# A change to a kernel

A Trainium2 kernel in raw Bass. Each change is traced through the code before it is run; then its result is given, and at the end why.

## The inputs

From the reference program:

~~~python
kernel_name = 'mk_xattn_ffn_d2_seqx_r8_62f09e'
~~~

The reference program's inputs, by name, type and shape:

~~~text
x: float32 [16, 128, 256]
ctx_2048: float32 [16, 128, 256]
L0_xattn_w: float32 [256]
L0_xattn_u: float32 [256]
L0_ffn_gate_w: float32 [16, 256]
L0_ffn_w13: float32 [16, 352, 256]
L0_ffn_w2: float32 [16, 256, 176]
L0_ffn_sw13: float32 [704, 256]
L0_ffn_sw2: float32 [256, 352]
L1_ffn_weight: float32 [256, 256]
L1_ffn_scale: float32 [256]
~~~

## The kernel

This version passes the check below. Parts that the changes do not touch are left out, as marked.

~~~python
from contextlib import ExitStack
import concourse.bass as bass
from concourse import mybir
F32 = mybir.dt.float32
F32R = mybir.dt.float32r
F16 = mybir.dt.float16
ALU = mybir.AluOpType
ACT = mybir.ActivationFunctionType
AX_X = mybir.AxisListType.X
P = 128
BATCH, POS, FEAT = 16, 128, 256
HALF = FEAT // P
BB = 4
BLOCKS = BATCH // BB
# ... lines 15 to 19 left out
CH = POS // HEADS
PAIRS = HEADS // 2
STACK = 6 * CH
LN_EPS = 1e-5
BALL_EPS = 1e-7
MAX_NORM = 0.99
NEG = -1e38
CLAMP = 60.0
W_SCALE = 64.0
# ... lines 29 to 45 stand in the diff
    return [(n, slot - wkv_start(n)) for n in range(BLOCKS) if 0 <= slot - wkv_start(n) < SLOTS]
def route_parts():
    parts, landed, had = [], [], [0, 0, 0]
    for r in range(ROUTED * BLOCKS):
        j = r % ROUTED
        cuts = []
        row = j * P
        while row < (j + 1) * P:
            e = row // INNER
            end = min((e + 1) * INNER, (j + 1) * P)
            cuts.append((e, row - j * P, end - j * P))
            row = end
        had[r % 3] += len(cuts)
        parts.append(cuts)
        landed.append(16 * had[r % 3])
    return parts, landed
def bank_uses():
# ... lines 63 to 91 stand in the diff
    misc_no, score_no = bank_uses()
    score_of = {no: key for key, no in score_no.items()}
    parts, parts_in = route_parts()
    c_scratch = nc.dram_tensor("c_scratch", (2, EXPERTS, TOK), F32, kind="Internal").ap()
    q_scratch = nc.dram_tensor("q_scratch", (2, 2, P, FEAT), F32, kind="Internal").ap()
    m_scratch = nc.dram_tensor("m_scratch", (2, HEADS, FEAT), F32, kind="Internal").ap()
    with ExitStack() as ctx:
        def sb(name, shape, dt=F32):
            return ctx.enter_context(nc.sbuf_tensor(name, shape, dt))
        def bank(name):
            return ctx.enter_context(nc.psum_tensor(name, [P, 512], F32))
        w13_hi = sb("w13_hi", [P, TILES, 2, HALF, P], F16)
        w13_lo = sb("w13_lo", [P, TILES, 2, HALF, P], F16)
        w2_hi = sb("w2_hi", [P, TILES, FEAT], F16)
        w2_lo = sb("w2_lo", [P, TILES, FEAT], F16)
        gw = sb("gw", [P, HALF, EXPERTS])
        gw_hi = sb("gw_hi", [P, HALF, EXPERTS], F16)
        gw_lo = sb("gw_lo", [P, HALF, EXPERTS], F16)
        arena = sb("arena", [P, 9 * FEAT])
        stage = [arena[:, 3 * FEAT * i:3 * FEAT * (i + 1)] for i in range(3)]
        ysb = arena[:, 0:HALF * TOK].rearrange("p (h t) -> p h t", h=HALF)
        kraw = arena[0:STACK, 4 * FEAT:8 * FEAT].rearrange("p (a k) -> p a k", a=PAIRS)
        vb = arena[:, 8 * FEAT:9 * FEAT].rearrange("p (h t) -> p h t", h=HALF)
        eye_sb = sb("eye_sb", [P, P])
        wu = sb("wu", [P, HALF, 2])
        ffn_sb = sb("ffn_sb", [P, HALF, FEAT])
# ... lines 118 to 124 stand in the diff
        top = sb("top", [P, BB, POS + 1])
        num_s = sb("num_s", [P, BB, POS + 1])
        den_s = sb("den_s", [P, BB, POS + 1])
        keep = sb("keep", [P, BB, POS])
        take = sb("take", [P, BB, POS])
        now = sb("now", [P, BB, POS])
        take_v = sb("take_v", [P, BB, POS])
        now_v = sb("now_v", [P, BB, POS])
        yk = take_v
        stats = sb("stats", [P, BB, 6])
        mv = sb("mv", [P, BB, 2])
        ve = sb("ve", [P, BB])
        rstd = sb("rstd", [P, BB])
# ... lines 138 to 147 left out
        xT_hi = [sb(f"xT_hi{i}", [P, HALF, TOK], F16) for i in range(2)]
        xT_lo = [sb(f"xT_lo{i}", [P, HALF, TOK], F16) for i in range(2)]
# ... lines 150 to 152 left out
        h_hi = [sb(f"h_hi{i}", [P, TOK], F16) for i in range(2)]
        h_lo = [sb(f"h_lo{i}", [P, TOK], F16) for i in range(2)]
        stats3 = sb("stats3", [P, 6])
        mv3 = sb("mv3", [P, 2])
        ve3 = sb("ve3", [P, 1])
        rstd3 = sb("rstd3", [P, 1])
        q = sb("q", [P, FEAT])
        q_hi = sb("q_hi", [P, FEAT], F32R)
        q_lo = sb("q_lo", [P, FEAT], F32R)
        qz = [sb(f"qz{i}", [P, PAIRS, 2 * FEAT], F32R) for i in range(2)]
        ks = [sb(f"ks{i}", [P, PAIRS, FEAT], F32R) for i in range(2)]
        v_hi = sb("v_hi", [P, HALF, HEADS, CH + 1], F16)
        v_lo = sb("v_lo", [P, HALF, HEADS, CH + 1], F16)
# ... lines 166 to 173 stand in the diff
        mv4 = sb("mv4", [P, 2])
        ve4 = sb("ve4", [P, 1])
        rstd4 = sb("rstd4", [P, 1])
        x4n = sb("x4n", [P, FEAT])
        x4T = sb("x4T", [P, HALF, POS])
        fo = sb("fo", [P, FEAT])
        sc = sb("sc", [P, 12])
        gate_ps, up_ps = bank("gate_ps"), bank("up_ps")
        y_ps = [bank("y_ps0"), bank("y_ps1")]
# ... lines 183 to 192 left out
        x_in = sem("x_in")
# ... lines 194 to 200 left out
        exps_ready = sem("exps_ready")
        vs_ready = sem("vs_ready")
        yk_ready = sem("yk_ready")
# ... lines 204 to 219 left out
        pr_hi_ready = sem("pr_hi_ready")
# ... lines 221 to 248 left out
        av_done = sem("av_done")
# ... lines 250 to 252 left out
        misc_written = sem("misc_written")
# ... lines 254 to 259 left out
        stored = sem("stored")
# ... lines 261 to 264 left out
        N_CONSTS = 2
        N_SET = 12
        block = ctx.enter_context(nc.Block())
        @block.sync
        def _(sp):
            def load_const(dst, src):
                sp.dma_start(dst, src).then_inc(consts_in, 16)
            sp.dma_start(wu[:, :, :], decay_bonus).then_inc(early_in, 16)
# ... lines 273 to 283 stand in the diff
                for h in range(HALF):
                    sp.dma_start(vT[:, h, :, :], ctx_feat[BB * n:BB * n + BB, h * P:(h + 1) * P, :].rearrange("b p t -> p b t")).then_inc(v_in, 16)
                if n == 0:
                    load_const(ffn_sb[:, :, :], ffn_w)
                    load_const(ffn_s[:, :], ffn_scale.partition_broadcast(P))
# ... lines 289 to 295 stand in the diff
                    if n >= 2:
                        for i in range(3):
                            last = max(r for r in range(ROUTED * (n - 1)) if r % 3 == i)
                            sp.wait_ge(route_in[i], parts_in[last])
                    sp.dma_start(c_scratch[n % 2], cT[:, :]).then_inc(route_out, 16)
            def route(slot):
                t = (slot + 3) // 3
                n, j = t // TILES, t % TILES
                if slot % 3 == 0 and 0 <= t < TILES * BLOCKS and j < ROUTED:
# ... lines 305 to 321 left out
            def attention(m, a):
# ... lines 323 to 339 left out
                    sp.dma_start(q_scratch[i, 0], q_hi[:, :].bitcast(F32)).then_inc(q_out[i], 16)
                    sp.wait_ge(q_lo_ready, m + 1)
                    sp.dma_start(q_scratch[i, 1], q_lo[:, :].bitcast(F32)).then_inc(q_out[i], 16)
                if a == 4:
                    sp.wait_ge(q_out[i], 32 * (m // 2 + 1))
                    if m >= 2:
                        sp.wait_ge(score_written, score_no[("exp", m - 2, 7)])
                    for row, part, head, col in ((0, 0, 0, 0), (16, 1, 0, 0), (64, 0, 0, 0),
# ... lines 348 to 354 stand in the diff
                    sp.dma_start(m_scratch[i], shift[:, :].bitcast(F32)).then_inc(shift_out, 16)
                    sp.wait_ge(shift_out, 16 * (m + 1))
                    for half in range(2):
                        sp.dma_start(qz[i][STACK + half:STACK + half + 1, :, half * FEAT:(half + 1) * FEAT].bitcast(F32),
# ... lines 359 to 365 stand in the diff
                for m, a in attn_steps(slot):
                    attention(m, a)
                for n, w in wkv_steps(slot):
                    wkv(n, w)
            sp.wait_ge(stored, 16 * BATCH)
        @block.gpsimd
        def _(pool):
            nc.gpsimd.memset(neg_half[:, :], -0.5).then_inc(consts_set, 1)
# ... lines 374 to 383 left out
            def norm_scale(var_ready, no, dst, src, width, rstd_ready):
                pool.wait_ge(var_ready, no)
                nc.gpsimd.tensor_tensor(dst, src, neg_half[:, 0:width], ALU.pow).then_inc(rstd_ready, 1)
            def moe(slot):
                t, r = slot // 3, slot % 3
                if r == 2 and 0 <= t < TILES * BLOCKS:
# ... lines 390 to 397 left out
                    nc.gpsimd.tensor_tensor(w2_lo[:, j, :], stage[j % 3][:, 2 * FEAT:3 * FEAT], w2_hi[:, j, :],
                                            ALU.subtract).then_inc(w2_lo_ready, 1)
            def attention(m, a):
                i = m % 2
                if a == 0:
                    norm_scale(var3_ready, m + 1, rstd3[:, :], ve3[:, :], 1, rstd3_ready)
                if a == 1:
                    pool.wait_ge(q_hi_ready, m + 1)
# ... lines 406 to 447 stand in the diff
            for slot in range(FIRST_SLOT, LAST_SLOT + 1):
                moe(slot)
                weights(slot)
                for m, a in attn_steps(slot):
                    attention(m, a)
                for n, w in wkv_steps(slot):
                    wkv(n, w)
        @block.scalar
        def _(act):
            def moe(slot):
                t, r = slot // 3, slot % 3
                if 0 <= t < TILES * BLOCKS:
# ... lines 460 to 464 left out
                    if r == 2:
# ... lines 466 to 468 left out
                        nc.scalar.activation(h_hi[t % 2][:, :], hb[t % 2][:, :], ACT.Copy).then_inc(h_hi_ready, 1)
                n = slot // SLOTS - 1
                if 0 <= n < BLOCKS and slot % SLOTS == 2:
# ... lines 472 to 474 left out
                    for c in range(HALF):
                        nc.scalar.activation(ysb[:, c, :], y_ps[c][:, :], ACT.Copy,
                                             scale=1.0 / (H_SCALE * W_SCALE)).then_inc(y_copied, 1)
            def weights(slot):
                if slot % 3 == 0 and 0 <= slot // 3 + 3 < TILES:
                    j = slot // 3 + 3
                    act.wait_ge(stage_in[j % 3], 16 * (j // 3 + 1))
                    nc.scalar.activation(w13_hi[:, j, :, :, :].rearrange("p a b c -> p (a b c)"),
                                         stage[j % 3][:, 0:2 * FEAT], ACT.Copy, scale=W_SCALE).then_inc(w13_hi_ready, 1)
                    act.wait_ge(w13_lo_ready, j + 1)
                    nc.scalar.activation(w2_hi[:, j, :], stage[j % 3][:, 2 * FEAT:3 * FEAT], ACT.Copy).then_inc(w2_hi_ready, 1)
            def attention(m, a):
                i = m % 2
                if a == 1:
                    act.wait_ge(q_ready, m + 1)
                    if m >= 1:
                        act.wait_ge(q_out[(m - 1) % 2], 32 * ((m - 1) // 2 + 1))
                    nc.scalar.activation(q_hi[:, :], q[:, :], ACT.Copy).then_inc(q_hi_ready, 1)
                if a == 2:
                    act.wait_ge(kraw_in, 16 * (m + 1))
# ... lines 495 to 538 stand in the diff
                        nc.scalar.activation(keep[:, :, :], keep[:, :, :], ACT.Exp, bias=wu[:, h, 0:1]).then_inc(exps_ready, 1)
# ... lines 540 to 554 stand in the diff
                    nc.scalar.activation(cT[:, :], misc_ps[0:EXPERTS, :], ACT.Copy).then_inc(misc_read, 1)
            act.wait_ge(early_in, 16 * N_EARLY)
            nc.scalar.activation(gw_hi[:, :, :], gw[:, :, :], ACT.Copy, scale=W_SCALE).then_inc(gate_w_hi, 1)
            for slot in range(FIRST_SLOT, LAST_SLOT + 1):
                moe(slot)
                weights(slot)
                for m, a in attn_steps(slot):
                    attention(m, a)
# ... lines 563 to 565 left out
        def _(dve):
# ... lines 567 to 571 left out
            def norm_stats(xs, st, mean_var, var_eps, var_ready):
                for b, xb in enumerate(xs):
                    ins = nc.vector.bn_stats(st[b], xb)
                link(ins)
                for b in range(len(xs)):
                    ins = nc.vector.bn_aggr(mean_var[b], st[b])
                link(ins)
                nc.vector.tensor_scalar(var_eps[0], var_eps[1], LN_EPS, None, ALU.add).then_inc(var_ready, 1)
            def moe(slot):
                t, r = slot // 3, slot % 3
                if 0 <= t < TILES * BLOCKS:
# ... lines 583 to 595 left out
                        if t >= 2:
                            dve.wait_ge(h_lo_ready, t - 1)
                        if j < ROUTED:
                            nc.vector.tensor_tensor(hb[t % 2][:, :], t1[:, :], up_ps[:, :], ALU.mult).then_inc(h_ready, 1)
                        else:
                            nc.vector.scalar_tensor_tensor(hb[t % 2][:, :], t1[:, :], ROUTE_SCALE, up_ps[:, :], ALU.mult,
                                                           ALU.mult).then_inc(h_ready, 1)
                n = slot // SLOTS - 1
# ... lines 604 to 610 stand in the diff
            def weights(slot):
                if slot % 3 == 0 and 0 <= slot // 3 + 3 < TILES:
                    j = slot // 3 + 3
                    dve.wait_ge(stage_in[j % 3], 16 * (j // 3 + 1))
                    part = stage[j % 3][:, 2 * FEAT:3 * FEAT]
                    nc.vector.tensor_scalar(part, part, W_SCALE, None, ALU.mult)
                    dve.wait_ge(w13_hi_ready, j + 1)
                    nc.vector.scalar_tensor_tensor(w13_lo[:, j, :, :, :].rearrange("p a b c -> p (a b c)"),
                                                   stage[j % 3][:, 0:2 * FEAT], W_SCALE,
# ... lines 620 to 626 stand in the diff
                    dve.wait_ge(rstd3_ready, m + 1)
                    if m >= 1:
                        dve.wait_ge(q_lo_ready, m)
                    nc.vector.tensor_scalar(q[:, :], xb, mv3[:, 0:1], rstd3[:, 0:1], ALU.subtract, ALU.mult).then_inc(q_ready, 1)
                if a == 3:
# ... lines 632 to 662 stand in the diff
                    nc.vector.tensor_tensor(fo[:, :], misc_ps[:, 0:FEAT], ffn_s[:, :], ALU.mult).then_inc(misc_read, 1)
# ... lines 664 to 676 stand in the diff
                    link(nc.vector.tensor_scalar(sc[:, 8:9], sc[:, 7:8], BALL_EPS, None, ALU.max))
                    link(nc.vector.reciprocal(sc[:, 9:10], sc[:, 8:9]))
                    link(nc.vector.tensor_scalar(sc[:, 10:11], sc[:, 9:10], MAX_NORM, 1.0, ALU.mult, ALU.min))
# ... lines 680 to 692 stand in the diff
                if w == 0:
                    dve.wait_ge(x_in, 16 * (n + 1))
                    block_norm(n, 0)
                if w == 1:
                    if n >= 1:
                        dve.wait_ge(misc_written, misc_no[("x2", n - 1, 1)])
# ... lines 699 to 706 stand in the diff
                        dve.wait_ge(misc_read, misc_no[("k", n, h)])
                        for b in range(BB):
                            ins = nc.vector.tensor_tensor_scan(top[:, b, 1:POS + 1], wu[:, h, 0:1].to_broadcast([P, POS]),
# ... lines 710 to 775 stand in the diff
                    link(nc.vector.tensor_reduce(small[:, 2, :], route[:, :, :], AX_X, ALU.add))
                    link(nc.vector.tensor_scalar(small[:, 2, :], small[:, 2, :], 1e-20, None, ALU.add))
                    link(nc.vector.reciprocal(small[:, 3, :], small[:, 2, :]))
                    link(nc.vector.tensor_scalar(small[:, 3, :], small[:, 3, :], ROUTE_SCALE, None, ALU.mult))
                    nc.vector.tensor_tensor(route[:, :, :], route[:, :, :],
                                            small[:, 3, :].unsqueeze(2).to_broadcast([P, BB, EXPERTS]), ALU.mult).then_inc(route_set, 1)
            for i in range(2):
                nc.vector.memset(ks[i][STACK:P, :, :].bitcast(F32), 1.0).then_inc(consts_set, 1)
# ... lines 784 to 786 left out
            for slot in range(FIRST_SLOT, LAST_SLOT + 1):
# ... lines 788 to 794 left out
        def _(pe):
            def misc_free(key):
                if misc_no[key] > 1:
                    pe.wait_ge(misc_read, misc_no[key] - 1)
# ... lines 799 to 810 left out
            def down(t):
# ... lines 812 to 817 left out
                for c in range(HALF):
                    cols = slice(c * P, (c + 1) * P)
                    nc.tensor.matmul(y_ps[c][:, :], w2_hi[:, j, cols], h_hi[t % 2][:, :], start=(j == 0), stop=False)
                    nc.tensor.matmul(y_ps[c][:, :], w2_lo[:, j, cols], h_hi[t % 2][:, :], start=False, stop=False)
                    ins = nc.tensor.matmul(y_ps[c][:, :], w2_hi[:, j, cols], h_lo[t % 2][:, :], start=False,
                                           stop=(j == TILES - 1))
                ins.then_inc(y_done, 1)
            def moe(slot):
                t, r = slot // 3, slot % 3
                n, j = t // TILES, t % TILES
                if 0 <= t < TILES * BLOCKS:
                    if r == 0:
                        if j == 0:
                            pe.wait_ge(misc_read, misc_no[("x2", n, 1)])
# ... lines 832 to 840 left out
                if r == 2 and 0 <= t - 1 < TILES * BLOCKS:
                    down(t - 1)
                b = slot // SLOTS - 1
                if 0 <= b < BLOCKS and slot % SLOTS == 4:
                    pe.wait_ge(y_copied, 2 * (b + 1))
                    for bb in range(BB):
                        for c in range(HALF):
                            col = (bb % 2) * FEAT + c * P
                            ins = nc.tensor.transpose(y_ps[bb // 2][:, col:col + P], ysb[:, c, bb * P:(bb + 1) * P], eye_sb[:, :])
# ... lines 850 to 857 stand in the diff
                        pe.wait_ge(ks_ready, m + 1)
                    score_free(("max", m, v))
                    for half in range(2):
                        col = half * FEAT + tt * P
# ... lines 862 to 883 stand in the diff
                        if m >= 1:
                            pe.wait_ge(att_ready, m)
                    pe.wait_ge(pr_lo_ready, 8 * m + e + 1)
                    for half in range(2):
                        h = p + PAIRS * half
                        for tt in range(HALF):
                            cols = slice(half * FEAT + tt * P, half * FEAT + (tt + 1) * P)
# ... lines 891 to 912 stand in the diff
                        ins = nc.tensor.matmul(misc_ps[:, 0:FEAT], x4T[:, h, :], ffn_sb[:, h, :], start=(h == 0), stop=(h == HALF - 1))
# ... lines 914 to 938 stand in the diff
                    for b in range(BB):
                        for k in range(HALF):
                            tok = slice(b * P, (b + 1) * P)
                            for xt, wt in ((xT_hi, gw_hi), (xT_lo, gw_hi), (xT_hi, gw_lo)):
                                ins = nc.tensor.matmul(misc_ps[:, b * EXPERTS:(b + 1) * EXPERTS], xt[i][:, k, tok], wt[:, k, :],
# ... lines 944 to 950 stand in the diff
                        ins = nc.tensor.transpose(misc_ps[0:EXPERTS, b * P:(b + 1) * P], route[:, b, :], eye_sb[:, :])
                    ins.then_inc(misc_written, 1)
            pe.wait_ge(early_in, 16 * N_EARLY)
            pe.wait_ge(consts_in, 16 * N_CONSTS)
            pe.wait_ge(consts_set, N_SET)
            for slot in range(FIRST_SLOT, LAST_SLOT + 1):
                moe(slot)
                for m, a in attn_steps(slot):
# ... lines 959 to 999 left out
~~~

## The check

Each version is built for the chip and then run in the instruction-level simulator with its race detector on. The run must end, and the outputs must be finite and agree with the reference within bounds. A version can fail by a data race, a semaphore race, a deadlock, NaN or inf, wrong values, a read of memory that it has not written, or a refusal by the build. The simulator fills memory that was never written with NaN and refuses most reads of bytes that still belong to an earlier tile.

## Change 1, to the kernel above

~~~diff
--- before.py
+++ after.py
@@ -29,17 +29,21 @@
 H_SCALE = 8.0
 ROUTE_SCALE = H_SCALE * 0.5 / (W_SCALE * W_SCALE)
 SLOTS = 3 * TILES
-WKV_START = 23 - SLOTS
-WKV_HALF = 13
-ATTN_GAP = 18
+WKV_START = 6 - SLOTS
+K_TURN, HALVES, HALF_GAP, Y_TURN = 3, 6, 16, 18
+X2_NORM, X2_TURN, GATE, TOP, ROUTE = 42, 46, 51, 53, 60
+ATTN_GAP, ATTN_LAST_GAP = 18, 18
+MAXIMA, SHIFT, EXPS, VALUES, VALUES_OUT, ATT_TURN, X4_TURN, FFN = 8, 17, 22, 25, 34, 35, 39, 41
+V_SPLIT = 16
 FIRST_SLOT = WKV_START
-ATTN_LAST = 38
+ATTN_LAST = FFN + 6
 ROUTED = EXPERTS * INNER // P
-LAST_SLOT = SLOTS * BLOCKS + 5 + ATTN_GAP * (BB - 1) + ATTN_LAST
+LAST_SLOT = SLOTS * BLOCKS + 5 + ATTN_LAST_GAP * (BB - 1) + ATTN_LAST
 def wkv_start(n):
     return WKV_START + SLOTS * n
 def attn_start(m):
-    return SLOTS * (m // BB + 1) + 5 + ATTN_GAP * (m % BB)
+    gap = ATTN_LAST_GAP if m // BB == BLOCKS - 1 else ATTN_GAP
+    return SLOTS * (m // BB + 1) + 5 + gap * (m % BB)
 def attn_steps(slot):
     return [(m, slot - attn_start(m)) for m in range(BATCH) if 0 <= slot - attn_start(m) <= ATTN_LAST]
 def wkv_steps(slot):
@@ -63,29 +67,29 @@
     misc, score = {}, {}
     for slot in range(FIRST_SLOT, LAST_SLOT + 1):
         for m, a in attn_steps(slot):
-            if 6 <= a < 14:
-                score[("max", m, a - 6)] = len(score) + 1
-            if a == 14:
+            if MAXIMA <= a < MAXIMA + 8:
+                score[("max", m, a - MAXIMA)] = len(score) + 1
+            if a == SHIFT:
                 misc[("shift", m)] = len(misc) + 1
-            if 18 <= a < 26:
-                score[("exp", m, a - 18)] = len(score) + 1
-            if a == 29:
+            if EXPS <= a < EXPS + 8:
+                score[("exp", m, a - EXPS)] = len(score) + 1
+            if a == ATT_TURN:
                 misc[("att", m)] = len(misc) + 1
-            if a == 32:
+            if a == X4_TURN:
                 misc[("x4", m)] = len(misc) + 1
-            if a == 33:
+            if a == FFN:
                 misc[("ffn", m)] = len(misc) + 1
         for n, w in wkv_steps(slot):
             for h in range(HALF):
-                if w == 3 + h:
+                if w == K_TURN + h:
                     misc[("k", n, h)] = len(misc) + 1
-                if w == 16 + WKV_HALF * h:
+                if w == HALVES + Y_TURN + HALF_GAP * h:
                     misc[("y", n, h)] = len(misc) + 1
-                if w == 33 + 2 * h:
+                if w == X2_TURN + 2 * h:
                     misc[("x2", n, h)] = len(misc) + 1
-            if w == 38:
+            if w == GATE:
                 misc[("gate", n)] = len(misc) + 1
-            if w == 46:
+            if w == ROUTE:
                 misc[("route", n)] = len(misc) + 1
     return misc, score
 def build(nc, x, ctx_feat, ctx_heads, experts, gate_w, decay_bonus, ffn_w, ffn_scale, eye, out):
@@ -118,7 +122,7 @@
         ffn_s = sb("ffn_s", [P, FEAT])
         neg_half = sb("neg_half", [P, BB])
         pos_half = sb("pos_half", [P, 1])
-        res = [sb(f"res{i}", [P, BB, FEAT]) for i in range(3)]
+        res = [sb(f"res{i}", [P, BB, FEAT]) for i in range(BLOCKS)]
         xn = sb("xn", [P, BB, FEAT])
         vT = sb("vT", [P, HALF, BB, POS])
         kT = [sb(f"kT{h}", [P, BB, POS]) for h in range(HALF)]
@@ -166,8 +170,8 @@
         mx = sb("mx", [P, HALF, HEADS])
         shift = sb("shift", [HEADS, FEAT], F32R)
         pr = [sb(f"pr{i}", [P, 2 * FEAT]) for i in range(2)]
-        pr_hi = [sb(f"pr_hi{i}", [P, 2 * FEAT], F16) for i in range(2)]
-        pr_lo = [sb(f"pr_lo{i}", [P, 2 * FEAT], F16) for i in range(2)]
+        pr_hi = [sb(f"pr_hi{i}", [P, 2 * FEAT], F16) for i in range(4)]
+        pr_lo = [sb(f"pr_lo{i}", [P, 2 * FEAT], F16) for i in range(4)]
         rsum = sb("rsum", [P, HALF * HEADS])
         att = sb("att", [P, HALF, POS])
         stats4 = sb("stats4", [P, 6])
@@ -273,11 +277,7 @@
             sp.dma_start(eye_sb[:, :], eye).then_inc(early_in, 16)
             sp.dma_start(gw[:, :, :], gate_w).then_inc(early_in, 16)
             def load(n):
-                if n >= 3:
-                    sp.wait_ge(stored, 16 * BB * (n - 2))
-                sp.dma_start(res[n % 3][:, :, :], x[BB * n:BB * n + BB].rearrange("b t c -> t b c")).then_inc(x_in, 16)
-                if n >= 3:
-                    sp.wait_ge(x_in, 16 * (n - 2))
+                sp.dma_start(res[n][:, :, :], x[BB * n:BB * n + BB].rearrange("b t c -> t b c")).then_inc(x_in, 16)
                 if n >= 1:
                     sp.wait_ge(v_in, 32 * n)
                     sp.wait_ge(vs_ready, 4 * n)
@@ -289,7 +289,7 @@
             def wkv(n, w):
                 if w == 0:
                     load(n)
-                if w == 47:
+                if w == ROUTE + 1:
                     sp.wait_ge(misc_read, misc_no[("route", n)])
                     if n >= 1:
                         sp.wait_ge(route_out, 16 * n)
@@ -348,7 +348,7 @@
                                                  (32, 0, 4, FEAT), (48, 1, 4, FEAT), (80, 0, 4, FEAT)):
                         src = q_scratch[i, part, head * CH:(head + PAIRS) * CH, :].rearrange("(p c) t -> c p t", c=CH)
                         sp.dma_start(qz[i][row:row + CH, :, col:col + FEAT].bitcast(F32), src).then_inc(qz_in[i], 16)
-                if a == 15:
+                if a == SHIFT + 1:
                     sp.wait_ge(misc_read, misc_no[("shift", m)])
                     if m >= 2:
                         sp.wait_ge(shift_in, 32 * (m - 1))
@@ -359,7 +359,7 @@
                                      m_scratch[i:i + 1, half * PAIRS:(half + 1) * PAIRS, :]).then_inc(shift_in, 16)
                 if a == ATTN_LAST:
                     sp.wait_ge(res_ready, m + 1)
-                    sp.dma_start(out[m], res[(m // BB) % 3][:, m % BB, :]).then_inc(stored, 16)
+                    sp.dma_start(out[m], res[m // BB][:, m % BB, :]).then_inc(stored, 16)
             for slot in range(FIRST_SLOT, LAST_SLOT + 1):
                 weights(slot)
                 route(slot)
@@ -406,42 +406,44 @@
                     if m >= 1:
                         pool.wait_ge(q_out[(m - 1) % 2], 32 * ((m - 1) // 2 + 1))
                     nc.gpsimd.tensor_tensor(q_lo[:, :], q[:, :], q_hi[:, :].bitcast(F32), ALU.subtract).then_inc(q_lo_ready, 1)
-                if a == 10:
+                if a == V_SPLIT:
                     pool.wait_ge(v_hi_ready, 2 * (m + 1))
                     for st in range(HALF):
                         ins = nc.gpsimd.tensor_tensor(v_lo[:, st, :, 0:CH], vb[:, st, :].rearrange("p (h c) -> p h c", h=HEADS),
                                                       v_hi[:, st, :, 0:CH], ALU.subtract)
                     ins.then_inc(v_ready, 1)
-                if 19 <= a < 27:
-                    e = a - 19
+                if EXPS + 1 <= a < EXPS + 9:
+                    e = a - EXPS - 1
                     pool.wait_ge(pr_hi_ready, 8 * m + e + 1)
-                    if 8 * m + e >= 2:
-                        pool.wait_ge(av_done, 8 * m + e - 1)
-                    nc.gpsimd.tensor_tensor(pr_lo[e % 2][:, :], pr[e % 2][:, :], pr_hi[e % 2][:, :],
+                    if 8 * m + e >= 4:
+                        pool.wait_ge(av_done, 8 * m + e - 3)
+                    nc.gpsimd.tensor_tensor(pr_lo[e % 4][:, :], pr[e % 2][:, :], pr_hi[e % 4][:, :],
                                             ALU.subtract).then_inc(pr_lo_ready, 1)
-                if a == 30:
+                if a == ATT_TURN + 1:
                     norm_scale(var4_ready, m + 1, rstd4[:, :], ve4[:, :], 1, rstd4_ready)
-                if a == 35:
+                if a == FFN + 2:
                     pool.wait_ge(square_ready, m + 1)
                     nc.gpsimd.tensor_tensor(sc[:, 1:2], sc[:, 0:1], pos_half[:, :], ALU.pow).then_inc(norm_ready, 1)
             def wkv(n, w):
                 if w == 0:
                     norm_scale(var_ready, 2 * n + 1, rstd[:, :], ve[:, :], BB, rstd_ready)
-                if w == 30:
+                if w == X2_NORM:
                     norm_scale(var_ready, 2 * n + 2, rstd[:, :], ve[:, :], BB, rstd_ready)
                 for h in range(HALF):
                     c = 2 * n + h
-                    if w == 7 + WKV_HALF * h:
+                    if w == HALVES + 1 + HALF_GAP * h:
                         pool.wait_ge(top_ready, c + 1)
                         nc.gpsimd.tensor_tensor(keep[:, :, :], top[:, :, 0:POS], top[:, :, 1:POS + 1],
                                                 ALU.subtract).then_inc(gaps_ready, 1)
                         nc.gpsimd.tensor_tensor(take[:, :, :], kT[h][:, :, :], top[:, :, 1:POS + 1],
                                                 ALU.subtract).then_inc(gaps_ready, 1)
-                    if w == 9 + WKV_HALF * h:
+                    if w == HALVES + 3 + HALF_GAP * h:
                         if c == 0:
                             pool.wait_ge(v_in, 32)
                         elif h == 0:
                             pool.wait_ge(v_in, 32 * (n + 1))
+                        if c >= 1:
+                            pool.wait_ge(misc_written, misc_no[("y", (c - 1) // 2, (c - 1) % 2)])
                         pool.wait_ge(exps_ready, 3 * c + 3)
                         nc.gpsimd.tensor_tensor(take_v[:, :, :], take[:, :, :], vT[:, h, :, :], ALU.mult).then_inc(vs_ready, 1)
                         nc.gpsimd.tensor_tensor(now_v[:, :, :], now[:, :, :], vT[:, h, :, :], ALU.mult).then_inc(vs_ready, 1)
@@ -495,44 +497,44 @@
                     if m >= 2:
                         act.wait_ge(score_written, score_no[("exp", m - 2, 7)])
                     nc.scalar.activation(ks[i][0:STACK, :, :], kraw, ACT.Copy).then_inc(ks_hi_ready, 1)
-                if a == 14:
+                if a == SHIFT:
                     act.wait_ge(misc_written, misc_no[("shift", m)])
                     if m >= 1:
                         act.wait_ge(shift_out, 16 * m)
                     nc.scalar.activation(shift[:, :], misc_ps[0:HEADS, 0:FEAT], ACT.Copy, scale=-1.0).then_inc(misc_read, 1)
-                if 18 <= a < 26:
-                    e = a - 18
+                if EXPS <= a < EXPS + 8:
+                    e = a - EXPS
                     no = score_no[("exp", m, e)]
                     act.wait_ge(score_written, no)
                     if 8 * m + e >= 2:
                         act.wait_ge(pr_lo_ready, 8 * m + e - 1)
                     nc.scalar.activation(pr[e % 2][:, :], score_ps[no % 2][:, :], ACT.Exp, scale=1.0 / CH).then_inc(exp_read, 1)
                     act.wait_ge(exp_read, 8 * m + e + 1)
-                    if 8 * m + e >= 2:
-                        act.wait_ge(av_done, 8 * m + e - 1)
-                    nc.scalar.activation(pr_hi[e % 2][:, :], pr[e % 2][:, :], ACT.Copy).then_inc(pr_hi_ready, 1)
-                if a == 10:
+                    if 8 * m + e >= 4:
+                        act.wait_ge(av_done, 8 * m + e - 3)
+                    nc.scalar.activation(pr_hi[e % 4][:, :], pr[e % 2][:, :], ACT.Copy).then_inc(pr_hi_ready, 1)
+                if a == V_SPLIT:
                     act.wait_ge(vb_in, 16 * (m + 1))
                     if m >= 1:
                         act.wait_ge(av_done, 8 * m)
                     for st in range(HALF):
                         nc.scalar.activation(v_hi[:, st, :, 0:CH], vb[:, st, :].rearrange("p (h c) -> p h c", h=HEADS),
                                              ACT.Copy).then_inc(v_hi_ready, 1)
-                if a == 32:
+                if a == X4_TURN:
                     act.wait_ge(misc_written, misc_no[("x4", m)])
                     nc.scalar.activation(x4T[:, :, :], misc_ps[:, 0:FEAT].rearrange("p (h t) -> p h t", h=HALF),
                                          ACT.Copy).then_inc(misc_read, 1)
-                if a == 36:
+                if a == FFN + 3:
                     act.wait_ge(norm1_ready, m + 1)
                     nc.scalar.activation(sc[:, 3:4], sc[:, 2:3], ACT.Tanh).then_inc(tanh1_ready, 1)
             def wkv(n, w):
                 for h in range(HALF):
                     c = 2 * n + h
-                    if w == 3 + h:
+                    if w == K_TURN + h:
                         act.wait_ge(misc_written, misc_no[("k", n, h)])
                         nc.scalar.activation(kT[h][:, :, :], misc_ps[:, :].rearrange("p (b t) -> p b t", b=BB),
                                              ACT.Copy).then_inc(misc_read, 1)
-                    if w == 8 + WKV_HALF * h:
+                    if w == HALVES + 2 + HALF_GAP * h:
                         if c == 0:
                             act.wait_ge(early_in, 16 * N_EARLY)
                         act.wait_ge(gaps_ready, 2 * c + 2)
@@ -540,15 +542,15 @@
                         nc.scalar.activation(take[:, :, :], take[:, :, :], ACT.Exp).then_inc(exps_ready, 1)
                         act.wait_ge(own_ready, c + 1)
                         nc.scalar.activation(now[:, :, :], now[:, :, :], ACT.Exp).then_inc(exps_ready, 1)
-                    if w == 33 + 2 * h:
+                    if w == X2_TURN + 2 * h:
                         if n >= 2:
                             act.wait_ge(up_ready, TILES * (n - 1))
                         act.wait_ge(misc_written, misc_no[("x2", n, h)])
                         nc.scalar.activation(xT_hi[n % 2][:, h, :], misc_ps[:, :], ACT.Copy).then_inc(x2_hi_ready, 1)
-                if w == 38:
+                if w == GATE:
                     act.wait_ge(misc_read, misc_no[("gate", n)])
                     nc.scalar.activation(ex[:, :, :], lg[:, :, :], ACT.Exp, scale=1.0 / W_SCALE).then_inc(logits_exp, 1)
-                if w == 46:
+                if w == ROUTE:
                     act.wait_ge(misc_written, misc_no[("route", n)])
                     if n >= 1:
                         act.wait_ge(route_out, 16 * n)
@@ -604,7 +606,7 @@
                 if 0 <= n < BLOCKS and slot % SLOTS == 4:
                     dve.wait_ge(y_turned, n + 1)
                     for c in range(2):
-                        part = res[n % 3][:, 2 * c:2 * c + 2, :]
+                        part = res[n][:, 2 * c:2 * c + 2, :]
                         ins = nc.vector.tensor_tensor(part, part, y_ps[c][:, :].rearrange("p (b f) -> p b f", b=2), ALU.add)
                     ins.then_inc(y_added, 1)
                     dve.wait_ge(y_added, n + 1)
@@ -620,7 +622,7 @@
                                                    w13_hi[:, j, :, :, :].rearrange("p a b c -> p (a b c)"),
                                                    ALU.mult, ALU.subtract).then_inc(w13_lo_ready, 1)
             def attention(m, a):
-                xb = res[(m // BB) % 3][:, m % BB, :]
+                xb = res[m // BB][:, m % BB, :]
                 if a == 0:
                     norm_stats([xb], [stats3[:, :]], [mv3[:, :]], (ve3[:, :], mv3[:, 1:2]), var3_ready)
                 if a == 1:
@@ -632,31 +634,31 @@
                     dve.wait_ge(ks_hi_ready, m + 1)
                     low = ks[m % 2][64:STACK, :, :]
                     nc.vector.tensor_tensor(low, kraw[64:STACK, :, :], low.bitcast(F32), ALU.subtract).then_inc(ks_ready, 1)
-                if 6 <= a < 14:
-                    v = a - 6
+                if MAXIMA <= a < MAXIMA + 8:
+                    v = a - MAXIMA
                     p, tt = v // 2, v % 2
                     no = score_no[("max", m, v)]
                     dve.wait_ge(score_written, no)
                     dst = mx[:, tt, :].rearrange("q (a p) -> q a p", a=2)[:, :, p]
                     nc.vector.tensor_reduce(dst, score_ps[no % 2][:, :].rearrange("q (a k) -> q a k", a=2), AX_X,
                                             ALU.max).then_inc(max_read, 1)
-                if a == 28:
+                if a == VALUES_OUT:
                     dve.wait_ge(av_done, 8 * (m + 1))
                     link(nc.vector.reciprocal(rsum[:, :], av[:, :, CH]))
                     if m >= 1:
                         dve.wait_ge(misc_written, misc_no[("att", m - 1)])
                     nc.vector.tensor_tensor(att[:, :, :].rearrange("p t (h c) -> p (t h) c", h=HEADS), av[:, :, 0:CH],
                                             rsum[:, :].unsqueeze(2).to_broadcast([P, HALF * HEADS, CH]), ALU.mult).then_inc(att_ready, 1)
-                if a == 29:
+                if a == ATT_TURN:
                     dve.wait_ge(misc_written, misc_no[("att", m)])
                     nc.vector.tensor_tensor(xb, xb, misc_ps[:, 0:FEAT], ALU.add).then_inc(misc_read, 1)
                     dve.wait_ge(misc_read, misc_no[("att", m)])
-                if a == 30:
+                if a == ATT_TURN + 1:
                     norm_stats([xb], [stats4[:, :]], [mv4[:, :]], (ve4[:, :], mv4[:, 1:2]), var4_ready)
-                if a == 31:
+                if a == ATT_TURN + 2:
                     dve.wait_ge(rstd4_ready, m + 1)
                     nc.vector.tensor_scalar(x4n[:, :], xb, mv4[:, 0:1], rstd4[:, 0:1], ALU.subtract, ALU.mult).then_inc(x4_ready, 1)
-                if a == 33:
+                if a == FFN:
                     dve.wait_ge(misc_written, misc_no[("ffn", m)])
                     if m == 0:
                         dve.wait_ge(consts_in, 16 * N_CONSTS)
@@ -664,13 +666,13 @@
                     dve.wait_ge(misc_read, misc_no[("ffn", m)])
                     nc.vector.tensor_tensor_reduce(x4n[:, :], fo[:, :], fo[:, :], 1.0, 0.0, ALU.mult, ALU.add,
                                                    sc[:, 0:1]).then_inc(square_ready, 1)
-                if a == 35:
+                if a == FFN + 2:
                     dve.wait_ge(norm_ready, m + 1)
                     nc.vector.tensor_scalar(sc[:, 2:3], sc[:, 1:2], BALL_EPS, None, ALU.max).then_inc(norm1_ready, 1)
                     dve.wait_ge(norm1_ready, m + 1)
                     link(nc.vector.tensor_scalar(sc[:, 4:5], sc[:, 2:3], BALL_EPS, None, ALU.add))
                     link(nc.vector.reciprocal(sc[:, 5:6], sc[:, 4:5]))
-                if a == 37:
+                if a == FFN + 4:
                     dve.wait_ge(tanh1_ready, m + 1)
                     link(nc.vector.tensor_tensor(sc[:, 6:7], sc[:, 3:4], sc[:, 5:6], ALU.mult))
                     link(nc.vector.tensor_tensor(sc[:, 7:8], sc[:, 1:2], sc[:, 6:7], ALU.mult))
@@ -680,13 +682,13 @@
                     link(nc.vector.tensor_tensor(sc[:, 11:12], sc[:, 10:11], sc[:, 6:7], ALU.mult))
                     nc.vector.scalar_tensor_tensor(xb, fo[:, :], sc[:, 11:12], xb, ALU.mult, ALU.add).then_inc(res_ready, 1)
             def block_norm(n, k):
-                r = res[n % 3]
+                r = res[n]
                 norm_stats([r[:, b, :] for b in range(BB)], [stats[:, b, :] for b in range(BB)],
                            [mv[:, b, :] for b in range(BB)], (ve[:, :], mv[:, :, 1]), var_ready)
             def block_normed(n, k):
                 dve.wait_ge(rstd_ready, 2 * n + k + 1)
                 for b in range(BB):
-                    ins = nc.vector.tensor_scalar(xn[:, b, :], res[n % 3][:, b, :], mv[:, b, 0:1], rstd[:, b:b + 1],
+                    ins = nc.vector.tensor_scalar(xn[:, b, :], res[n][:, b, :], mv[:, b, 0:1], rstd[:, b:b + 1],
                                                   ALU.subtract, ALU.mult)
                 ins.then_inc(xn_ready, 1)
             def wkv(n, w):
@@ -699,8 +701,8 @@
                     block_normed(n, 0)
                 for h in range(HALF):
                     c = 2 * n + h
-                    u = w - WKV_HALF * h
-                    if u == 6:
+                    u = w - HALVES - HALF_GAP * h
+                    if u == 0:
                         if c == 0:
                             dve.wait_ge(early_in, 16 * N_EARLY)
                             dve.wait_ge(consts_set, N_SET)
@@ -710,66 +712,66 @@
                                                                kT[h][:, b, :], NEG, ALU.add, ALU.max)
                         ins.then_inc(top_ready, 1)
                         dve.wait_ge(top_ready, c + 1)
-                    if u == 7:
+                    if u == 1:
                         link(nc.vector.scalar_tensor_tensor(now[:, :, :], kT[h][:, :, :], wu[:, h, 1:2], top[:, :, 0:POS],
                                                             ALU.add, ALU.subtract))
                         nc.vector.tensor_scalar(now[:, :, :], now[:, :, :], CLAMP, None, ALU.min).then_inc(own_ready, 1)
-                    if u == 8:
+                    if u == 3:
                         dve.wait_ge(exps_ready, 3 * c + 3)
                         for b in range(BB):
                             nc.vector.tensor_tensor_scan(den_s[:, b, 1:POS + 1], keep[:, b, :], take[:, b, :], 0.0,
                                                          ALU.mult, ALU.add)
-                    if u == 10:
+                    if u == 5:
                         dve.wait_ge(vs_ready, 2 * c + 2)
                         for b in range(BB):
                             ins = nc.vector.tensor_tensor_scan(num_s[:, b, 1:POS + 1], keep[:, b, :], take_v[:, b, :], 0.0,
                                                                ALU.mult, ALU.add)
                         link(ins)
-                    if u == 11:
+                    if u == 6:
                         if c >= 1:
                             dve.wait_ge(misc_written, misc_no[("y", (c - 1) // 2, (c - 1) % 2)])
                         nc.vector.tensor_tensor(yk[:, :, :], num_s[:, :, 0:POS], now_v[:, :, :], ALU.add)
                         link(nc.vector.tensor_tensor(now[:, :, :], den_s[:, :, 0:POS], now[:, :, :], ALU.add))
-                    if u in (12, 13):
-                        lo = 2 * (u - 12)
+                    if u in (8, 9):
+                        lo = 2 * (u - 8)
                         link(nc.vector.reciprocal(now[:, lo:lo + 2, :], now[:, lo:lo + 2, :]))
-                    if u == 14:
+                    if u == 11:
                         nc.vector.tensor_tensor(yk[:, :, :], yk[:, :, :], now[:, :, :], ALU.mult).then_inc(yk_ready, 1)
-                    if u == 16:
+                    if u == Y_TURN:
                         dve.wait_ge(misc_written, misc_no[("y", n, h)])
-                        part = res[n % 3][:, :, h * P:(h + 1) * P]
+                        part = res[n][:, :, h * P:(h + 1) * P]
                         nc.vector.tensor_tensor(part, part, misc_ps[:, :].rearrange("p (b f) -> p b f", b=BB),
                                                 ALU.add).then_inc(misc_read, 1)
-                if w == 30:
+                if w == X2_NORM:
                     dve.wait_ge(misc_read, misc_no[("y", n, 1)])
                     block_norm(n, 1)
-                if w == 31:
+                if w == X2_NORM + 1:
                     block_normed(n, 1)
                 for h in range(HALF):
-                    if w == 33 + 2 * h:
+                    if w == X2_TURN + 2 * h:
                         dve.wait_ge(x2_hi_ready, 2 * n + h + 1)
                         nc.vector.tensor_tensor(xT_lo[n % 2][:, h, :], misc_ps[:, :], xT_hi[n % 2][:, h, :],
                                                 ALU.subtract).then_inc(misc_read, 1)
-                if w == 38:
+                if w == GATE:
                     dve.wait_ge(misc_written, misc_no[("gate", n)])
                     logits = misc_ps[:, 0:BB * EXPERTS].rearrange("p (b e) -> p b e", b=BB)
                     link(nc.vector.tensor_reduce(lmax[:, :], logits, AX_X, ALU.max))
                     nc.vector.tensor_tensor(lg[:, :, :], logits, lmax[:, :].unsqueeze(2).to_broadcast([P, BB, EXPERTS]),
                                             ALU.subtract).then_inc(misc_read, 1)
-                if w == 40:
+                if w == TOP:
                     dve.wait_ge(logits_exp, n + 1)
                     link(nc.vector.tensor_reduce(small[:, 0, :], ex[:, :, :], AX_X, ALU.add))
                     link(nc.vector.reciprocal(small[:, 1, :], small[:, 0, :]))
                     link(nc.vector.tensor_tensor(probs[:, :, 0:EXPERTS], ex[:, :, :],
                                                  small[:, 1, :].unsqueeze(2).to_broadcast([P, BB, EXPERTS]), ALU.mult))
-                if w == 41:
+                if w == TOP + 1:
                     for b in range(BB):
                         ins = nc.vector.max(top8[:, b, :], probs[:, b, :])
                     link(ins)
                     for b in range(BB):
                         ins = nc.vector.match_replace(rest[:, b, :], top8[:, b, :], probs[:, b, :], 0.0)
                     link(ins)
-                if w == 42:
+                if w == TOP + 2:
                     if n >= 1:
                         dve.wait_ge(misc_written, misc_no[("route", n - 1)])
                     link(nc.vector.tensor_tensor(route[:, :, :], probs[:, :, 0:EXPERTS], rest[:, :, 0:EXPERTS], ALU.subtract))
@@ -850,8 +852,8 @@
                     ins.then_inc(y_turned, 1)
             def attention(m, a):
                 i = m % 2
-                if 6 <= a < 14:
-                    v = a - 6
+                if MAXIMA <= a < MAXIMA + 8:
+                    v = a - MAXIMA
                     p, tt = v // 2, v % 2
                     if v == 0:
                         pe.wait_ge(qz_in[i], 96 * (m // 2 + 1))
@@ -862,22 +864,22 @@
                         ins = nc.tensor.matmul(score_ps[score_no[("max", m, v)] % 2][:, half * FEAT:(half + 1) * FEAT], qz[i][0:STACK, p, col:col + P],
                                                ks[i][0:STACK, p, :], start=True, stop=True)
                     ins.then_inc(score_written, 1)
-                if a == 14:
+                if a == SHIFT:
                     misc_free(("shift", m))
                     pe.wait_ge(max_read, 8 * (m + 1))
                     for tt in range(HALF):
                         ins = nc.tensor.transpose(misc_ps[0:HEADS, tt * P:(tt + 1) * P], mx[:, tt, :], eye_sb[:, :])
                     ins.then_inc(misc_written, 1)
-                if 18 <= a < 26:
-                    e = a - 18
+                if EXPS <= a < EXPS + 8:
+                    e = a - EXPS
                     p, st = e // 2, e % 2
                     if e == 0:
                         pe.wait_ge(shift_in, 32 * (m + 1))
                     score_free(("exp", m, e))
                     nc.tensor.matmul(score_ps[score_no[("exp", m, e)] % 2][:, :], ks[i][0:STACK + 2, p, st * P:(st + 1) * P], qz[i][0:STACK + 2, p, :],
                                      start=True, stop=True).then_inc(score_written, 1)
-                if 20 <= a < 28:
-                    e = a - 20
+                if VALUES <= a < VALUES + 8:
+                    e = a - VALUES
                     p, st = e // 2, e % 2
                     if e == 0:
                         pe.wait_ge(v_ready, m + 1)
@@ -891,22 +893,22 @@
                             dst = av[:, tt * HEADS + h, :]
                             for pt, vt in ((pr_hi, v_hi), (pr_hi, v_lo), (pr_lo, v_hi)):
                                 first = e == 0 and half == 0 and tt == 0 and pt is pr_hi and vt is v_hi
-                                ins = nc.tensor.matmul(dst, pt[e % 2][:, cols], vt[:, st, h, :], start=first,
+                                ins = nc.tensor.matmul(dst, pt[e % 4][:, cols], vt[:, st, h, :], start=first,
                                                        stop=(e == 7 and pt is pr_lo), skip_group_check=True)
                     ins.then_inc(av_done, 1)
-                if a == 29:
+                if a == ATT_TURN:
                     misc_free(("att", m))
                     pe.wait_ge(att_ready, m + 1)
                     for tt in range(HALF):
                         ins = nc.tensor.transpose(misc_ps[:, tt * P:(tt + 1) * P], att[:, tt, :], eye_sb[:, :])
                     ins.then_inc(misc_written, 1)
-                if a == 32:
+                if a == X4_TURN:
                     misc_free(("x4", m))
                     pe.wait_ge(x4_ready, m + 1)
                     for h in range(HALF):
                         ins = nc.tensor.transpose(misc_ps[:, h * P:(h + 1) * P], x4n[:, h * P:(h + 1) * P], eye_sb[:, :])
                     ins.then_inc(misc_written, 1)
-                if a == 33:
+                if a == FFN:
                     misc_free(("ffn", m))
                     pe.wait_ge(misc_read, misc_no[("x4", m)])
                     for h in range(HALF):
@@ -914,25 +916,25 @@
                     ins.then_inc(misc_written, 1)
             def wkv(n, w):
                 for h in range(HALF):
-                    if w == 3 + h:
+                    if w == K_TURN + h:
                         misc_free(("k", n, h))
                         pe.wait_ge(xn_ready, 2 * n + 1)
                         for b in range(BB):
                             ins = nc.tensor.transpose(misc_ps[:, b * P:(b + 1) * P], xn[:, b, h * P:(h + 1) * P], eye_sb[:, :])
                         ins.then_inc(misc_written, 1)
-                    if w == 16 + WKV_HALF * h:
+                    if w == HALVES + Y_TURN + HALF_GAP * h:
                         misc_free(("y", n, h))
                         pe.wait_ge(yk_ready, 2 * n + h + 1)
                         for b in range(BB):
                             ins = nc.tensor.transpose(misc_ps[:, b * P:(b + 1) * P], yk[:, b, :], eye_sb[:, :])
                         ins.then_inc(misc_written, 1)
-                    if w == 33 + 2 * h:
+                    if w == X2_TURN + 2 * h:
                         misc_free(("x2", n, h))
                         pe.wait_ge(xn_ready, 2 * n + 2)
                         for b in range(BB):
                             ins = nc.tensor.transpose(misc_ps[:, b * P:(b + 1) * P], xn[:, b, h * P:(h + 1) * P], eye_sb[:, :])
                         ins.then_inc(misc_written, 1)
-                if w == 38:
+                if w == GATE:
                     misc_free(("gate", n))
                     pe.wait_ge(gate_w_lo, 1)
                     i = n % 2
@@ -944,7 +946,7 @@
                                                        start=(k == 0 and xt is xT_hi and wt is gw_hi),
                                                        stop=(k == HALF - 1 and wt is gw_lo))
                     ins.then_inc(misc_written, 1)
-                if w == 46:
+                if w == ROUTE:
                     misc_free(("route", n))
                     pe.wait_ge(route_set, n + 1)
                     for b in range(BB):
~~~

### Trace

1. Hunks in order.
- Constants: WKV_START 23-SLOTS → 6-SLOTS, named steps, HALF_GAP 16, ATTN_LAST 38 → 47.
- bank_uses: same keys at new steps.
- `res`: 3 → 4 buffers. `pr_hi`, `pr_lo`: 2 → 4 each.
- sync: `load` loses the `stored` and `x_in` waits; c_scratch step 47 → 61, shift step 15 → 18, store from `res[m // BB]`.
- gpsimd: V split 10 → 16, pr_lo indexed e%4 with an av_done lag of 4, new `misc_written` wait before `take_v`.
- scalar: the same renumbering, pr_hi e%4.
- vector: u now counts from HALVES, steps respaced, `res[n]`.
- tensor: renumbering, `pt[e % 4]`.

2. Does every WKV step still run? `wkv_steps` keeps w < SLOTS, and the largest step is now 61. TILES is not printed. The old c_scratch DMA stood at slot 70-SLOTS for n=0. Tile 0's `route` fires at slot -3, because t=(slot+3)//3 on a multiple of 3. If `route` waits for that DMA (its lines are left out), the old code needs 70-SLOTS < -3, so SLOTS ≥ 75. Step 61 then exists, and its slot moves to 67-SLOTS, which is earlier. x2's last turn is at 54-SLOTS, also ahead of slot 0. LAST_SLOT includes 54+47, so the last store runs.

3. Removed waits in `load`. With four blocks and four buffers no `res` is reused, so the `stored` wait protects nothing. Could the x_in semaphore mix loads n-1 and n? Before load(1), sync has passed `sp.wait_ge(misc_read, misc_no[("route", n)])` for n=0. That route follows vector's x_in wait of 16, so load 0 has landed. The same holds for n=2 and 3. `vT` is still held by `vs_ready, 4 * n`.

4. WKV half by hand, n=0, h=0. DVE scans `top` at w=6; DVE forms `now` and Pool forms keep/take at 7; ACT exponentiates at 8; Pool and DVE den at 9; num at 11; yk at 12; reciprocals at 14 and 15; product at 17; y turn at 24. Each wait names an earlier slot or an earlier engine step in its own slot. Den waits `exps_ready, 3 * c + 3`, num waits `vs_ready, 2 * c + 2`, and the turn waits yk_ready.

5. h=1 starts at w=22, before the h=0 turn at 24. Which shared buffers cross? `top` is rewritten at 22: Pool's reads fed gaps_ready, ACT followed, and DVE has already waited for exps_ready. Pool overwrites keep/take at 23 after `top_ready, c + 1`, which follows DVE's num scan. `now` is rewritten by DVE at 23; Pool's read of it preceded the vs_ready that DVE waited on at 11. `now_v` at 25 sits behind exps_ready, hence behind own_ready on DVE after yk was formed.

6. `take_v` is the dangerous one, since `yk = take_v`. At w=25 Pool overwrites what PE transposes at w=24. The added line is `pool.wait_ge(misc_written, misc_no[("y", (c - 1) // 2, (c - 1) % 2)])`. For c=1 that is y(0,0), raised by the last of four transposes. For c=2 it is y(0,1) at w=40 of block 0, well before block 1's w=9. The write is ordered, and PE needs nothing from Pool after that point to reach the turn.

7. Block tail: y(n,1) at 40, norm at 42 behind `misc_read y(n,1)`, normed at 43, x2 at 46 and 48, gate 51, top 53–55, route 60. `xn` for the next block waits `misc_written x2(n-1,1)`. xT_hi for n≥2 waits `up_ready, TILES * (n - 1)`, and that moe is over by slot SLOTS(n-1), while x2 is at SLOTS(n-1)+52. No backward wait appears.

8. Attention values. ACT writes pr_hi e at a=22+e, Pool pr_lo at 23+e, PE uses both at 25+e. For 8m+e=4, pr_hi[0] waits av_done ≥ 1, the value step at a=25; ACT is at 26. For e=7, it waits ≥ 4 (e=3, a=28), at a=29. At m=1, e=0 (global 8) it waits ≥ 5, meaning global 4, the previous user of index 0. The last is global 127, waiting ≥ 124. `pr` stays at two and waits `pr_lo_ready, 8 * m + e - 1`, so Pool has finished with e-2. It also covers Pool's read of pr_hi from e-4. PE waits pr_lo_ready 8m+e+1, which implies pr_hi.

9. V: ACT writes v_hi for m+1 at slot 34 of m, after `av_done, 8 * m`; the last AV of m is at a=32. v_lo follows v_hi_ready, and v_ready precedes a=25. `vb` is refilled by unseen sync lines; any refill for m+1 is at slot 18 or later of m, after Pool's a=16, so a wait on v_ready would not cycle. `av` restarts only after `att_ready, m`.

10. Scores: exp m e=4..7 falls in slots 26..29 with max m+1 v=0..3. bank_uses and PE both visit m before m+1, so numbers match issue order. Even and odd banks alternate exp and max; the readers sit in the same slots. score_free's body is left out, but the old schedule already mixed exp with max at slots 24 and 25. `mx` for m+1 is written after score_written of a matmul issued later than m's shift transposes; the Trainium skill's TensorE page says matmuls complete in program order.

11. misc bank: att m (a=35) and shift m+1 (a=17) meet in one slot. Numbering gives att first, PE issues it first, DVE reads it, then ACT reads shift. x4 at 39 and ffn at 41 keep one misc_read each. shift_in for m+1 is issued after misc_read of shift m+1, which PE writes after its wait of 32(m+1), so loads do not mix.

12. FFN tail: square 41, norm 43, tanh 44, result 45, store 47; each is behind its semaphore. `sc` and `x4n` return 18 slots later on the same chain.

13. Space grows by 4096 bytes for `res` (4·256·4) and 4·1024 = 4096 for the halves. The expert weights cost 3072 bytes per tile; the printed and inferred remainder is about 132 KB. At 25 or 26 tiles that approaches the SBUF page's roughly 208 KiB usable. TILES and several allocations are left out, so a total cannot be formed; this is the main doubt.

14. Forecast: no printed line leaves a race, cycle or stale read. The riskiest new access is Pool's `take_v` write beside PE's turn of `yk`, closed by the new misc_written wait. A build refusal for lack of space is the leading alternative, followed by a cycle through unseen waits.

Verdict before the run: it passes the check (chance of passing: 68 in 100).

### Result

The version passed the check.

## Why change 1 passed

A near version failed with a data race:

~~~text
RaceCondition: Single-core race (core 0)
WRITE(take_v) without proper synchronization with prior op READ(take_v) which is PE instruction #9, but this WRITE is only synchronized with PE instructions through #8.
Prior Instruction I-6310 :  PE Matmult wait:S[yk_ready]>=1 out=[dt.float32@misc_ps_set:[[512, 128], [1, 128]]] in=[dt.float32@eye_sb_set:[[128, 128], [1, 128]], dt.float32@take_v_set:[[512, 128], [1, 128]]] start_tensor_calc=True stop_tensor_calc=True is_transpose=True tile_size=(128, 128) tile_position=(0, 0) 
[cut]
~~~

From that version to this one:

~~~diff
--- before.py
+++ after.py
@@ -443,4 +443,6 @@
                         elif h == 0:
                             pool.wait_ge(v_in, 32 * (n + 1))
+                        if c >= 1:
+                            pool.wait_ge(misc_written, misc_no[("y", (c - 1) // 2, (c - 1) % 2)])
                         pool.wait_ge(exps_ready, 3 * c + 3)
                         nc.gpsimd.tensor_tensor(take_v[:, :, :], take[:, :, :], vT[:, h, :, :], ALU.mult).then_inc(vs_ready, 1)
~~~

The riskiest place is `yk = take_v`. With `HALVES` 6, `HALF_GAP` 16 and `Y_TURN` 18, half 0's turn falls at w=24 and Pool's half-1 `take_v` write at w=25.

In the earlier kernel the turn was at 16 and half 1's scan at 19. Vector waited for `misc_written` of y at 16 before it raised `top_ready` and `own_ready` for half 1, so Pool's `exps_ready` wait carried that order.

Now vector issues half 1's scan at 22 and `now` at 23, before its turn step at 24. `exps_ready` no longer implies that PE has read `yk`. Vector's own wait at u=6 comes at 28 and guards only its own write.

The added `pool.wait_ge(misc_written, misc_no[("y", (c - 1) // 2, (c - 1) % 2)])` restores the order: for c=1 it waits for y(0,0), raised by the last of four transposes.

Without it, the message names a WRITE of `take_v` unsynchronized with a PE read that waits `yk_ready` >= 1, the half-0 turn. The writer's instruction is cut; it is likely Pool's c=1 product. The deciding rule, that a write must be ordered after an earlier read on another engine, comes from the message and agrees with the architecture page on unsynchronized access. A chip run: not run.

The trace in hindsight. The forecast was right. Step 6 decided it: it singled out the Pool write at w=25 against the turn at w=24 and quoted the closing wait.

Step 5 does not list why the old `exps_ready` chain ceased to cover `yk`; step 6 needs only the new wait. Step 2 infers SLOTS from unseen `route` lines, step 9 reasons about an unseen `vb` refill, step 10 leans on the unseen `score_free`, and step 13's "about 132 KB" and "25 or 26 tiles" are guesses that the printed lines cannot confirm. The growth figures recount: 4096 bytes for `res` and 4096 for the four added half tiles.

The pass settles the space doubt and the unseen-wait doubt for this build in the simulator.

To carry over. When a retimed schedule lets one half start before the previous half's consumer step, recheck each aliased buffer whose protection ran through another engine's program order, and look for a direct wait on the reader's semaphore.
